# A change to a kernel

A Trainium2 kernel in raw Bass. Each change is traced through the code before it is run; then its result is given, and at the end why.

## The inputs

The reference program's inputs, by name, type and shape:

~~~text
x: float32 [4, 512, 512]
ctx_512: float32 [4, 512, 128]
mask_SxS2_bk1: bool [512, 512]
mask_BxS2_bf0: bool [4, 512]
g_xattn: float32 [1]
g_ffn: float32 [1]
L0_xattn_Wq: float32 [128, 128]
L0_xattn_bq: float32 [128]
L0_xattn_Wk: float32 [128, 128]
L0_xattn_bk: float32 [128]
L0_ffn_w_gate: float32 [2048, 512]
L0_ffn_w_up: float32 [2048, 512]
L0_ffn_w_down: float32 [512, 2048]
~~~

## The kernel

This version passes the check below. Parts that the changes do not touch are left out, as marked.

~~~python
from contextlib import ExitStack
import numpy as np
import concourse.bass as bass
from concourse import mybir
F32 = mybir.dt.float32
F16 = mybir.dt.float16
BF16 = mybir.dt.bfloat16
U8 = mybir.dt.uint8
ALU = mybir.AluOpType
ACT = mybir.ActivationFunctionType
AX = mybir.AxisListType
P = 128
B, S, D = 4, 512, 512
H = 128
I = 2048
TILES = S // P
T = B * TILES
KD = D // P
KI = I // P
NC = I // 512
CH = KD * 512
NH = 4
WARM = 8
EPS_LN = 1e-5
EPS_Q = 1e-5
QMAX = 127.0
LOW = 1536.0
ROUND = 1.5 * 2.0 ** 23
MAGIC = ROUND + float(0x6600)
MASKED = -1.5e35
NEG = -3.4028234663852886e38
SCALING = float(H) ** -0.5
GROUPS = [(0, 2), (2, 4), (4, 8), (8, 12), (12, 16)]
# ... lines 34 to 37 left out
def flamingo_block(nc, x, ctxT, attn_mask, pad_mask, gains, wqT, wkT, biases, w_gate, w_up, w_down, out):
    stack = ExitStack()
    with stack:
        def sb(name, shape, dt=F32):
            return stack.enter_context(nc.sbuf_tensor(name, shape, dt))
        def pb(name, shape, dt=F32):
            return stack.enter_context(nc.psum_tensor(name, shape, dt))
        def sem(name):
            return stack.enter_context(nc.semaphore(name))
# ... lines 47 to 63 left out
        nround_c = sb("nround_c", [P, 1])
# ... lines 65 to 105 left out
        inv2 = sb("inv2", [P, T])
        out_scale = sb("out_scale", [P, T])
        xqT = sb("xqT", [P, 2, TILES, KD, P], BF16)
        hid = sb("hid", [P, NH, I])
# ... lines 110 to 116 left out
        pA = pb("pA", [P, 512])
        pT16 = [p[:, :].bitcast(F16).rearrange("p (k t) -> p k t", t=P) for p in pT]
        pA16 = pA[:, :].bitcast(F16).rearrange("p (k t) -> p k t", t=P)
        first_banks = [pA, pT[0], pT[1], pU[0]]
# ... lines 121 to 144 left out
        down_k_done = sem("down_k_done")
        w_round_pool = sem("w_round_pool")
        w_round_dve = sem("w_round_dve")
        w_ready = sem("w_ready")
        q_done = sem("q_done")
        k_done = sem("k_done")
        q_ready = sem("q_ready")
# ... lines 152 to 158 left out
        scored = sem("scored")
# ... lines 160 to 186 left out
        xqT_ready = sem("xqT_ready")
# ... lines 188 to 194 left out
        inv2_ready = sem("inv2_ready")
        oscale_ready = sem("oscale_ready")
        hq_act = sem("hq_act")
        hq_dve = sem("hq_dve")
        hidT_done = sem("hidT_done")
        hidT_ready = sem("hidT_ready")
        down_half = sem("down_half")
        final_ready = sem("final_ready")
        HQ_BY = ["VA" if t < TILES or t % TILES == 1 or t == T - 1 else "AA" for t in range(T)]
        def hq_count(who, t, h):
            return "".join(HQ_BY)[:2 * t + h + 1].count(who)
        stages = [stage_a, stage_b, stage_a]
        ternary = [gate_w, up_w, down_w]
        w_dram = [w_gate, w_up, w_down]
        ABS_BY = ["AVAA", "AVAV", "AVAV"]
        ROUND_BY = ["VPVP", "PPPP", "PPPP"]
        def count(table, who, m, n):
            return "".join(table)[:NC * m + n + 1].count(who)
        block = stack.enter_context(nc.Block())
        @block.sync
        def _(sp):
            def load_x(g):
                t0, t1 = GROUPS[g]
                b, j0, j1 = t0 // TILES, t0 % TILES, (t1 - 1) % TILES + 1
                if b >= 2:
                    sp.wait_ge(w_ready, NC + b - 1)
                dst = x01[:, t0:t1, :] if b < 2 else x23[:, t0 - 2 * TILES:t1 - 2 * TILES, :]
                src = x[b, j0 * P:j1 * P, :].rearrange("(j p) d -> p j d", p=P)
                sp.dma_start(dst, src).then_inc(x_loaded[g], 16)
            def load_ctx(b):
                if b >= 2:
                    sp.wait_ge(k_done, b - 1)
                sp.dma_start(ctx_s[:, b % 2, :], ctxT[b]).then_inc(ctx_loaded[b], 16)
            def load_w(m, n):
                if m == 2:
                    sp.wait_ge(w_ready, n + 1)
                sp.dma_start(stages[m][:, n, :], w_dram[m][n]).then_inc(w_loaded[NC * m + n], 16)
            def store(t):
                sp.wait_ge(final_ready, t + 1)
                b, j = divmod(t, TILES)
                sp.dma_start(out[b, j * P:(j + 1) * P, :], xt(t)).then_inc(stored, 16)
            load_ctx(0)
            load_x(0)
            sp.dma_start(pad_u8, pad_mask.broadcast_to([P, B * S])).then_inc(mask_loaded, 16)
            sp.dma_start(attn_u8, attn_mask).then_inc(mask_loaded, 16)
            load_w(0, 0)
            load_w(0, 1)
# ... lines 242 to 254 left out
            for t in range(T):
                store(t)
            sp.wait_ge(stored, 16 * T)
        @block.gpsimd
        def _(pool):
            def pad_mask_bias(b0, b1):
                pool.tensor_scalar(pad_bias[:, b0:b1, :], pad_u8[:, b0 * S:b1 * S].rearrange("p (b t) -> p b t", t=S),
                                   MASKED, 1.0, ALU.mult, ALU.mult).then_inc(bias_made, 1)
            def attn_mask_bias(j0, j1):
                pool.tensor_scalar(attn_bias[:, j0:j1, :], attn_u8[:, j0 * S:j1 * S].rearrange("p (j t) -> p j t", t=S),
                                   MASKED, 1.0, ALU.mult, ALU.mult).then_inc(bias_made, 1)
            def mask(t):
                b, j = divmod(t, TILES)
                if t >= 2:
                    pool.wait_ge(masked, t - 1)
                pool.tensor_tensor(mask_bias[:, t % 2, :], attn_bias[:, j, :], pad_bias[:, b, :], ALU.add)\
                    .then_inc(mask_ready, 1)
            def rstd(g):
                t0, t1 = GROUPS[g]
                pool.wait_ge(stats1_done, t1)
                pool.tensor_scalar(ve1[:, t0:t1], mv1[:, t0:t1, 1], EPS_LN, 1.0, ALU.add, ALU.mult)\
                    .then_inc(ve1_done, 1)
                pool.wait_ge(ve1_done, g + 1)
                pool.tensor_tensor(rstd1[:, t0:t1], ve1[:, t0:t1], halves[:, 1:2].broadcast_to([P, t1 - t0]),
                                   ALU.pow).then_inc(rstd1_ready, 1)
            def residual1(t):
                probs_t = probs[:, t % TILES, :]
                pool.wait_ge(rgate_ready, group_of(t) + 1)
                pool.tensor_scalar(probs_t, probs_t, rgate[:, t:t + 1], 1.0, ALU.mult, ALU.mult).then_inc(gated, 1)
                pool.wait_ge(gated, t - TILES + 1)
                pool.tensor_tensor(xt(t), probs_t, xt(t), ALU.add).then_inc(x2_pool, 1)
            def std2(p):
                t0, t1 = pair(p)
                pool.wait_ge(stats2_done, t1)
                pool.tensor_scalar(ve2[:, t0:t1], mv2[:, t0:t1, 1], EPS_LN, 1.0, ALU.add, ALU.mult)\
                    .then_inc(ve2_done, 1)
                pool.wait_ge(ve2_done, p + 1)
                pool.tensor_tensor(sd2[:, t0:t1], ve2[:, t0:t1], halves[:, 0:1].broadcast_to([P, 2]),
                                   ALU.pow).then_inc(std2_ready, 1)
                pool.tensor_tensor(rs2[:, t0:t1], ve2[:, t0:t1], halves[:, 1:2].broadcast_to([P, 2]),
                                   ALU.pow).then_inc(std2_ready, 1)
            def centre(t):
                pool.wait_ge(stats2_done, t + 1)
                pool.tensor_scalar(probs[:, t % TILES, :], xt(t), mv2[:, t, 0:1], -1.0, ALU.subtract, ALU.mult)\
                    .then_inc(xm_pool, 1)
            def quantise_x(t):
                pool.wait_ge(ninv1_ready, t // 2 + 1)
                pool.wait_ge(xm_pool, t - TILES + 1)
                pool.tensor_scalar(probs[:, t % TILES, :], probs[:, t % TILES, :], ninv1[:, t:t + 1], MAGIC,
                                   ALU.mult, ALU.add).then_inc(xq_pool, 1)
            def gate_scales(p):
                t0, t1 = pair(p)
                pool.wait_ge(den1_done, p + 1)
                pool.wait_ge(std2_ready, 2 * p + 2)
                pool.tensor_tensor(xs[:, t0:t1], den1[:, t0:t1], rs2[:, t0:t1], ALU.mult).then_inc(xs_done, 1)
                if p == 0:
                    pool.wait_ge(ws127_done, 1)
                pool.wait_ge(xs_done, p + 1)
                pool.tensor_scalar(act_g[:, t0:t1], xs[:, t0:t1], ws127[:, 0:1], 1.0, ALU.mult, ALU.mult)\
                    .then_inc(act_g_ready, 1)
            def up_scales(p):
                t0, t1 = pair(p)
                if p == 0:
                    pool.wait_ge(ws127_done, 2)
                pool.tensor_scalar(act_u[:, t0:t1], xs[:, t0:t1], ws127[:, 1:2], 1.0, ALU.mult, ALU.mult)\
                    .then_inc(act_u_done, 1)
                pool.wait_ge(act_u_done, p + 1)
                pool.tensor_scalar(act_e[:, t0:t1], act_u[:, t0:t1], 1.0 / EPS_Q, 1.0, ALU.mult, ALU.mult)\
                    .then_inc(act_e_ready, 1)
            def weight_round(m, n):
                pool.wait_ge(winv_done, m + 1)
                pool.tensor_scalar(stages[m][:, n, :], stages[m][:, n, :], winv[:, m:m + 1], ROUND,
                                   ALU.mult, ALU.add).then_inc(w_round_pool, 1)
            def scale_out(t):
                if t == 0:
                    pool.wait_ge(down_k_done, 1)
                pool.wait_ge(den2_done, t + 1)
                pool.tensor_scalar(out_scale[:, t:t + 1], den2[:, t:t + 1], act_u[:, t:t + 1], down_k[:, :],
                                   ALU.mult, ALU.mult).then_inc(oscale_ready, 1)
            pool.memset(ones[:, :], 1.0).then_inc(consts, 1)
            pool.memset(round_c[:, :], ROUND).then_inc(consts, 1)
            pool.memset(nround_c[:, :], -ROUND).then_inc(consts, 1)
            pool.memset(magic_c[:, :], MAGIC).then_inc(consts, 1)
            pool.memset(halves[:, 0:1], 0.5).then_inc(consts, 1)
            pool.memset(halves[:, 1:2], -0.5).then_inc(consts, 1)
# ... lines 340 to 357 left out
            mask(3)
            rstd(1)
            std2(0)
            weight_round(0, 1)
            gate_scales(0)
            weight_round(0, 3)
            mask(4)
            mask(5)
            std2(1)
            gate_scales(1)
            for n in range(NC):
                weight_round(1, n)
            up_scales(0)
            up_scales(1)
            rstd(2)
            mask(6)
            mask(7)
            for n in range(NC):
                weight_round(2, n)
            scale_out(0)
            residual1(4)
            residual1(5)
            centre(4)
            centre(5)
            std2(2)
            residual1(6)
            residual1(7)
            scale_out(1)
            quantise_x(4)
            quantise_x(5)
            gate_scales(2)
            up_scales(2)
            centre(6)
            centre(7)
            std2(3)
            quantise_x(6)
            quantise_x(7)
            gate_scales(3)
            up_scales(3)
            scale_out(2)
            rstd(3)
            mask(8)
            mask(9)
            scale_out(3)
            for t in range(TILES, T):
                s, b = t % TILES, t // TILES
                a = TILES * (b + 1)
# ... lines 405 to 438 left out
        def _(act):
            def weight_abs(m, n):
                act.wait_ge(w_loaded[NC * m + n], 16)
                act.activation(ternary[m][:, n, :, :].rearrange("p k n -> p (k n)"), stages[m][:, n, :], ACT.Abs,
                               accum_out=abs_part[:, m, n:n + 1]).then_inc(abs_act, 1)
            def weight_sign(m, n):
                if ROUND_BY[m][n] == "P":
                    act.wait_ge(w_round_pool, count(ROUND_BY, "P", m, n))
                else:
                    act.wait_ge(w_round_dve, count(ROUND_BY, "V", m, n))
                act.activation(ternary[m][:, n, :, :].rearrange("p k n -> p (k n)"), stages[m][:, n, :], ACT.Sign,
                               bias=nround_c[:, :]).then_inc(w_ready, 1)
            def q_copy(b):
                act.wait_ge(q_done, b + 1)
                if b >= 2:
                    act.wait_ge(score_done, TILES * (b - 1))
                act.activation(qT[:, b % 2, :], pA[:, :], ACT.Identity, scale=SCALING, bias=bqs[:, :])\
                    .then_inc(q_ready, 1)
            def k_copy(b):
                act.wait_ge(k_done, b + 1)
                act.activation(kT[:, b % 2, :], pA[:, :], ACT.Identity, bias=bias_s[:, 1:2]).then_inc(k_ready, 1)
            def exp(t):
                act.wait_ge(negb_ready, group_of(t) + 1)
                act.activation(probs[:, t % TILES, :], probs[:, t % TILES, :], ACT.Exp, scale=rstd1[:, t:t + 1],
                               bias=negb[:, t:t + 1], accum_out=sums[:, t:t + 1]).then_inc(exp_done, 1)
            def centre(t):
                act.wait_ge(stats2_done, t + 1)
                act.activation(probs[:, t % TILES, :], xt(t), ACT.Identity, scale=-1.0,
                               bias=mv2[:, t, 0:1]).then_inc(xm_act, 1)
            def quantise_x(t):
                act.wait_ge(ninv1_ready, t // 2 + 1)
                act.activation(probs[:, t % TILES, :], probs[:, t % TILES, :], ACT.Identity,
                               scale=ninv1[:, t:t + 1], bias=magic_c[:, :]).then_inc(xq_act, 1)
            def silu(t, n):
                c = NC * t + n
                if n == 0:
                    if t % 2 == 0:
                        act.wait_ge(act_g_ready, t // 2 + 1)
                    if t >= NH:
                        act.wait_ge(hidT_done, 2 * (t - NH) + 2)
                    if t == NH - 1:
                        act.wait_ge(bias_made, 4)
                act.wait_ge(gate_done, c + 1)
                act.activation(hid[:, t % NH, n * 512:(n + 1) * 512], pG[n % 2][:, :], ACT.Silu,
                               scale=act_g[:, t:t + 1]).then_inc(silu_done, 1)
            def quantise_hidden(t, h):
                act.wait_ge(inv2_ready, t + 1)
                part = hid[:, t % NH, h * 1024:(h + 1) * 1024]
                act.activation(part, part, ACT.Identity, scale=inv2[:, t:t + 1], bias=magic_c[:, :])\
                    .then_inc(hq_act, 1)
            def copy_hiddenT(t, h):
                act.wait_ge(hidT_done, 2 * t + h + 1)
                if t:
                    act.wait_ge(down_half, 2 * (t - 1) + h + 1)
                act.activation(hidT[:, 8 * h:8 * h + 8, :], pT16[h], ACT.Copy, bias=-LOW).then_inc(hidT_ready, 1)
            act.dma_start(wq_s[:, :], wqT).then_inc(wq_loaded, 16)
            act.dma_start(bias_s[:, :], biases).then_inc(bias_loaded, 16)
# ... lines 496 to 500 left out
            q_copy(0)
            k_copy(0)
            weight_abs(0, 0)
            exp(0)
            exp(1)
            weight_abs(0, 2)
            centre(0)
            centre(1)
            weight_abs(0, 3)
            act.wait_ge(consts, 6)
            quantise_x(0)
            quantise_x(1)
            weight_sign(0, 0)
            exp(2)
            exp(3)
            weight_sign(0, 1)
            silu(0, 0)
            weight_sign(0, 2)
            silu(0, 1)
            weight_sign(0, 3)
            silu(0, 2)
            silu(0, 3)
            centre(2)
            centre(3)
            silu(1, 0)
            silu(1, 1)
            weight_abs(1, 0)
            silu(1, 2)
            silu(1, 3)
            quantise_x(2)
            quantise_x(3)
            weight_abs(1, 2)
            for n in range(NC):
                silu(2, n)
            q_copy(1)
            k_copy(1)
            for n in range(NC):
                weight_sign(1, n)
                silu(3, n)
            weight_abs(2, 0)
            weight_abs(2, 2)
            quantise_hidden(0, 1)
            quantise_hidden(1, 1)
            copy_hiddenT(0, 0)
            copy_hiddenT(0, 1)
            for n in range(NC):
                weight_sign(2, n)
            quantise_hidden(2, 1)
            copy_hiddenT(1, 0)
            for t in range(TILES, 2 * TILES):
                exp(t)
            copy_hiddenT(1, 1)
            q_copy(2)
            copy_hiddenT(2, 0)
            k_copy(2)
            quantise_hidden(3, 1)
            for t in range(TILES, T):
                s, b = t % TILES, t // TILES
                a = TILES * (b + 1)
# ... lines 560 to 562 left out
                if s == 3 and b + 2 < B:
                    q_copy(b + 2)
                silu(t, 1)
                if "A" == HQ_BY[t - 1][0]:
                    quantise_hidden(t - 1, 0)
                if s == 3 and b + 2 < B:
                    k_copy(b + 2)
# ... lines 570 to 582 left out
        def _(pe):
            def weight_sum(m):
                pe.wait_ge(abs_act, count(ABS_BY, "A", m, NC - 1))
                if "V" in ABS_BY[m]:
                    pe.wait_ge(abs_dve, count(ABS_BY, "V", m, NC - 1))
                if m:
                    pe.wait_ge(wsum_read, m)
                pe.matmul(pD[:, 0:NC], ones[:, :], abs_part[:, m, :], start=True, stop=True)\
                  .then_inc(wsum_done, 1)
            def project_q(b):
                pe.wait_ge(ctx_loaded[b], 16)
                pe.matmul(pA[:, :], wq_s[:, :], ctx_s[:, b % 2, :], start=True, stop=True).then_inc(q_done, 1)
            def project_k(b):
                pe.wait_ge(q_ready, b + 1)
                pe.matmul(pA[:, :], wk_s[:, :], ctx_s[:, b % 2, :], start=True, stop=True).then_inc(k_done, 1)
            def score(t, bank):
                b, j = divmod(t, TILES)
                pe.matmul(bank[:, :], qT[:, b % 2, j * P:(j + 1) * P], kT[:, b % 2, :], start=True, stop=True)\
                  .then_inc(score_done, 1)
            def transpose_x(p):
                if p < 2:
                    pe.wait_ge(xq_act, 2 * p + 2)
                else:
                    pe.wait_ge(xq_pool, 2 * p + 2 - TILES)
                for i in range(2):
                    halves16 = probs[:, (2 * p + i) % TILES, :].bitcast(F16)\
                        .rearrange("p (c two) -> p c two", two=2)
                    for k in range(KD):
                        ins = pe.transpose(pA16[:, KD * i + k, :], halves16[:, k * P:(k + 1) * P, 0], ident[:, :])
                ins.then_inc(xT_done, 1)
            def gate(t, n):
                c = NC * t + n
                if n == 0 and t % 2 == 0:
                    pe.wait_ge(xqT_ready, t // 2 + 1)
                if t == 0:
                    pe.wait_ge(w_ready, n + 1)
                if c >= 2:
                    pe.wait_ge(silu_done, c - 1)
                for k in range(KD):
# ... lines 622 to 624 left out
            def up(t, n):
                c = NC * t + n
                if t == 0:
                    pe.wait_ge(w_ready, NC + n + 1)
                if c >= 2:
                    pe.wait_ge(prod_done, c - 1)
                for k in range(KD):
                    ins = pe.matmul(pU[n % 2][:, :], xqT[:, t // TILES % 2, t % TILES, k, :], up_w[:, n, k, :],
                                    start=k == 0, stop=k == KD - 1)
                ins.then_inc(up_done, 1)
            def transpose_hidden(t, h):
                halves16 = hid[:, t % NH, :].bitcast(F16).rearrange("p (c two) -> p c two", two=2)
                if HQ_BY[t][h] == "A":
                    pe.wait_ge(hq_act, hq_count("A", t, h))
                else:
                    pe.wait_ge(hq_dve, hq_count("V", t, h))
                if t:
                    pe.wait_ge(hidT_ready, 2 * t + h - 1)
                for k in range(8):
                    c0 = (8 * h + k) * P
                    ins = pe.transpose(pT16[h][:, k, :], halves16[:, c0:c0 + P, 0], ident[:, :])
                ins.then_inc(hidT_done, 1)
            def down(t, quarter):
                if quarter == 0:
                    if t:
                        pe.wait_ge(final_ready, t)
                    else:
                        pe.wait_ge(w_ready, 3 * NC)
                if quarter % 2 == 0:
                    pe.wait_ge(hidT_ready, 2 * t + quarter // 2 + 1)
                for k in range(4 * quarter, 4 * quarter + 4):
                    ins = pe.matmul(pD[:, :], hidT[:, k, :], down_w[:, k // KD, k % KD, :],
                                    start=k == 0, stop=k == KI - 1)
                if quarter % 2 == 1:
                    ins.then_inc(down_half, 1)
# ... lines 660 to 669 left out
            pe.wait_ge(consts, 6)
            pe.wait_ge(ident_made, 3)
            pe.wait_ge(scored, 1)
            transpose_x(0)
            weight_sum(0)
            for n in range(NC):
                gate(0, n)
            for n in range(NC):
                gate(1, n)
            pe.wait_ge(xqT_ready, 1)
            transpose_x(1)
            weight_sum(1)
            for n in range(NC):
                gate(2, n)
            pe.wait_ge(xqT_ready, 2)
            project_q(1)
            project_k(1)
            for n in range(NC):
                if n == 0:
                    pe.wait_ge(scored, TILES)
                gate(3, n)
                up(0, n)
            weight_sum(2)
            pe.wait_ge(k_ready, 2)
            score(TILES, pA)
            for n in range(NC):
                up(1, n)
            pe.wait_ge(scored, TILES + 1)
            score(TILES + 1, pA)
            transpose_hidden(0, 0)
            transpose_hidden(0, 1)
            for n in range(NC):
                up(2, n)
            pe.wait_ge(scored, TILES + 2)
            score(TILES + 2, pA)
            for n in range(NC):
                up(3, n)
            pe.wait_ge(scored, TILES + 3)
            score(TILES + 3, pA)
            pe.wait_ge(wsum_read, 3)
            for q in range(4):
                down(0, q)
            transpose_hidden(1, 0)
            transpose_hidden(1, 1)
            for q in range(4):
                down(1, q)
            transpose_hidden(2, 0)
            pe.wait_ge(scored, 2 * TILES)
            project_q(2)
            transpose_hidden(2, 1)
            project_k(2)
            pe.wait_ge(k_ready, 3)
            transpose_x(2)
            pe.wait_ge(xqT_ready, 3)
            transpose_x(3)
            for t in range(TILES, T):
                s, b = t % TILES, t // TILES
# ... lines 727 to 747 left out
                if s == 0 and more:
                    pe.wait_ge(k_ready, b + 2)
                    pe.wait_ge(xqT_ready, 2 * b + (1 if b >= 2 else 2))
                    score(a, pA)
                if s == 1 and more:
                    pe.wait_ge(scored, a + 2)
                    score(a + 2, pA)
                if s == 3 and b + 2 < B:
                    pe.wait_ge(scored, a + TILES)
                    project_q(b + 2)
                down(t - 2, 0)
                gate(t, 1)
                up(t, 1)
                if s == 0 and b >= 2:
                    if more:
                        pe.wait_ge(scored, a + 1)
                    transpose_x(t // 2 + 1)
                if s == 3 and b + 2 < B:
# ... lines 766 to 769 left out
                if s == 0 and more:
                    pe.wait_ge(scored, a + 1)
                    pe.wait_ge(xqT_ready, 2 * b + 2)
                    score(a + 1, pA)
                if s == 1 and more:
# ... lines 775 to 795 left out
        def _(dve):
            def stats1(t0, t1):
                dve.wait_ge(x_loaded[group_of(t0)], 16)
                for t in range(t0, t1):
                    dve.bn_stats(st1[:, t, :], xt(t)).then_inc(stats1_part, 1)
                for t in range(t0, t1):
                    dve.wait_ge(stats1_part, t + 1)
                    dve.bn_aggr(mv1[:, t, :], st1[:, t, :]).then_inc(stats1_done, 1)
            def score(t, bank):
                dve.wait_ge(score_done, t + 1)
                dve.wait_ge(stats1_done, t + 1)
                if t >= TILES:
                    dve.wait_ge(xT_done, (t - TILES) // 2 + 1)
                dve.scalar_tensor_tensor(probs[:, t % TILES, :], xt(t), mv1[:, t, 0:1], bank[:, :],
                                         ALU.subtract, ALU.mult).then_inc(scored, 1)
                dve.wait_ge(scored, t + 1)
                dve.wait_ge(mask_ready, t + 1)
                dve.tensor_tensor_reduce(probs[:, t % TILES, :], probs[:, t % TILES, :], mask_bias[:, t % 2, :],
                                         1.0, NEG, ALU.add, ALU.max, mx[:, t:t + 1]).then_inc(masked, 1)
            def exp_bias(g):
                t0, t1 = GROUPS[g]
                dve.wait_ge(masked, t1)
                dve.wait_ge(rstd1_ready, g + 1)
                dve.scalar_tensor_tensor(negb[:, t0:t1], mx[:, t0:t1], -1.0, rstd1[:, t0:t1], ALU.mult, ALU.mult)\
                   .then_inc(negb_ready, 1)
            def gate_sums(g):
                t0, t1 = GROUPS[g]
                dve.wait_ge(exp_done, t1)
                dve.scalar_tensor_tensor(ssum[:, t0:t1], mx[:, t0:t1], MASKED / 2, sums[:, t0:t1],
                                         ALU.is_gt, ALU.mult).then_inc(ssum_done, 1)
                dve.wait_ge(ssum_done, g + 1)
                dve.reciprocal(rsum[:, t0:t1], ssum[:, t0:t1]).then_inc(rsum_done, 1)
                dve.wait_ge(rsum_done, g + 1)
                dve.tensor_scalar(rgate[:, t0:t1], rsum[:, t0:t1], tanh_g[:, 0:1], None, ALU.mult)\
                   .then_inc(rgate_ready, 1)
            def residual1(t):
                dve.wait_ge(rgate_ready, group_of(t) + 1)
                dve.scalar_tensor_tensor(xt(t), probs[:, t % TILES, :], rgate[:, t:t + 1], xt(t),
                                         ALU.mult, ALU.add).then_inc(x2_dve, 1)
            def stats2(t):
                if t < TILES:
                    dve.wait_ge(x2_dve, t + 1)
                else:
                    dve.wait_ge(x2_pool, t - TILES + 1)
                dve.bn_stats(st2[:, t, :], xt(t)).then_inc(stats2_part, 1)
                dve.wait_ge(stats2_part, t + 1)
                dve.bn_aggr(mv2[:, t, :], st2[:, t, :]).then_inc(stats2_done, 1)
            def absmax_x(t):
                if t < TILES:
                    dve.wait_ge(xm_act, t + 1)
                else:
                    dve.wait_ge(xm_pool, t - TILES + 1)
                dve.tensor_reduce(am1[:, t:t + 1], probs[:, t % TILES, :], AX.X, ALU.max, apply_absolute_value=True)\
                   .then_inc(am1_done, 1)
            def inverse_x(p):
                t0, t1 = pair(p)
                dve.wait_ge(am1_done, t1)
                dve.wait_ge(std2_ready, 2 * p + 1)
                dve.scalar_tensor_tensor(den1[:, t0:t1], sd2[:, t0:t1], QMAX * EPS_Q, am1[:, t0:t1],
                                         ALU.mult, ALU.add).then_inc(den1_done, 1)
                dve.wait_ge(den1_done, p + 1)
                dve.reciprocal(rec1[:, t0:t1], den1[:, t0:t1]).then_inc(rec1_done, 1)
                dve.wait_ge(rec1_done, p + 1)
                dve.tensor_scalar(ninv1[:, t0:t1], rec1[:, t0:t1], -QMAX, None, ALU.mult).then_inc(ninv1_ready, 1)
            def reciprocal_scale(p):
                t0, t1 = pair(p)
                dve.wait_ge(act_e_ready, p + 1)
                dve.reciprocal(rec_e[:, t0:t1], act_e[:, t0:t1]).then_inc(rec_e_done, 1)
            def copy_xT(p):
                b = p // 2
                dve.wait_ge(xT_done, p + 1)
                if b >= 2:
                    dve.wait_ge(up_done, NC * (TILES * (b - 2) + 2 * (p % 2) + 2))
                dve.tensor_scalar(xqT[:, b % 2, 2 * (p % 2):2 * (p % 2) + 2, :, :].rearrange("p j k t -> p (j k) t"),
                                  pA16, -LOW, None, ALU.add).then_inc(xqT_ready, 1)
            def product(t, n):
                c = NC * t + n
                dve.wait_ge(up_done, c + 1)
                dve.wait_ge(silu_done, c + 1)
                part = hid[:, t % NH, n * 512:(n + 1) * 512]
                dve.tensor_tensor(part, pU[n % 2][:, :], part, ALU.mult).then_inc(prod_done, 1)
            def absmax_hidden(t, h):
                dve.wait_ge(prod_done, NC * t + 2 * h + 2)
                dve.tensor_reduce(am2[:, t, h:h + 1], hid[:, t % NH, h * 1024:(h + 1) * 1024], AX.X, ALU.max,
                                  apply_absolute_value=True).then_inc(am2_part, 1)
            def inverse_hidden(t):
                dve.wait_ge(am2_part, 2 * t + 2)
                dve.tensor_tensor(am2m[:, t:t + 1], am2[:, t, 0:1], am2[:, t, 1:2], ALU.max).then_inc(am2_done, 1)
                dve.wait_ge(am2_done, t + 1)
                dve.wait_ge(rec_e_done, t // 2 + 1)
                dve.scalar_tensor_tensor(den2[:, t:t + 1], am2m[:, t:t + 1], 1.0 / QMAX, rec_e[:, t:t + 1],
                                         ALU.mult, ALU.add).then_inc(den2_done, 1)
                dve.wait_ge(den2_done, t + 1)
                dve.reciprocal(inv2[:, t:t + 1], den2[:, t:t + 1]).then_inc(inv2_ready, 1)
            def quantise_hidden(t, h):
                dve.wait_ge(inv2_ready, t + 1)
                part = hid[:, t % NH, h * 1024:(h + 1) * 1024]
                dve.tensor_scalar(part, part, inv2[:, t:t + 1], MAGIC, ALU.mult, ALU.add).then_inc(hq_dve, 1)
            def residual2(t):
                dve.wait_ge(down_half, 2 * t + 2)
                dve.wait_ge(oscale_ready, t + 1)
                dve.scalar_tensor_tensor(xt(t), pD[:, :], out_scale[:, t:t + 1], xt(t), ALU.mult, ALU.add)\
                   .then_inc(final_ready, 1)
            def weight_abs(m, n):
                dve.wait_ge(w_loaded[NC * m + n], 16)
                dve.tensor_reduce(abs_part[:, m, n:n + 1], stages[m][:, n, :], AX.X, ALU.add,
                                  apply_absolute_value=True).then_inc(abs_dve, 1)
            def weight_scale(m):
                dve.wait_ge(wsum_done, m + 1)
                dve.tensor_reduce(wsum[:, m:m + 1], pD[:, 0:NC], AX.X, ALU.add).then_inc(wsum_read, 1)
                dve.wait_ge(wsum_read, m + 1)
                dve.tensor_scalar(wscale[:, m:m + 1], wsum[:, m:m + 1], 1.0 / (D * I), EPS_Q, ALU.mult, ALU.add)\
# ... lines 908 to 913 left out
                else:
                    dve.tensor_scalar(down_k[:, :], wscale[:, 2:3], tanh_g[:, 1:2], None, ALU.mult)\
                       .then_inc(down_k_done, 1)
            def weight_round(m, n):
                dve.wait_ge(winv_done, m + 1)
                dve.tensor_scalar(stages[m][:, n, :], stages[m][:, n, :], winv[:, m:m + 1], ROUND,
                                  ALU.mult, ALU.add).then_inc(w_round_dve, 1)
            dve.wait_ge(bias_loaded, 16)
            dve.tensor_scalar(bqs[:, :], bias_s[:, 0:1], SCALING, None, ALU.mult).then_inc(bqs_done, 1)
            stats1(0, 2)
            score(0, first_banks[0])
            score(1, first_banks[1])
            exp_bias(0)
            stats1(2, 4)
            weight_abs(0, 1)
            dve.wait_ge(tanh_done, 1)
            gate_sums(0)
            residual1(0)
            residual1(1)
            stats2(0)
            stats2(1)
            score(2, first_banks[2])
            absmax_x(0)
            absmax_x(1)
            inverse_x(0)
            score(3, first_banks[3])
            exp_bias(1)
            weight_scale(0)
            weight_round(0, 0)
            copy_xT(0)
            weight_round(0, 2)
            gate_sums(1)
            residual1(2)
            residual1(3)
            stats2(2)
            stats2(3)
            weight_abs(1, 1)
            absmax_x(2)
            absmax_x(3)
            inverse_x(1)
            weight_abs(1, 3)
            copy_xT(1)
            weight_scale(1)
            stats1(4, 8)
            reciprocal_scale(0)
            reciprocal_scale(1)
            for n in range(NC):
                product(0, n)
                if n == 1:
                    absmax_hidden(0, 0)
            absmax_hidden(0, 1)
            inverse_hidden(0)
            quantise_hidden(0, 0)
            weight_abs(2, 1)
            weight_abs(2, 3)
            score(4, pA)
            for n in range(NC):
                product(1, n)
                if n == 1:
                    absmax_hidden(1, 0)
            absmax_hidden(1, 1)
            inverse_hidden(1)
            quantise_hidden(1, 0)
            weight_scale(2)
            score(5, pA)
            for n in range(NC):
                product(2, n)
                if n == 1:
                    absmax_hidden(2, 0)
            absmax_hidden(2, 1)
            inverse_hidden(2)
            quantise_hidden(2, 0)
            score(6, pA)
            for n in range(NC):
                product(3, n)
                if n == 1:
                    absmax_hidden(3, 0)
            absmax_hidden(3, 1)
            inverse_hidden(3)
            quantise_hidden(3, 0)
            score(7, pA)
            exp_bias(2)
            residual2(0)
            gate_sums(2)
            stats2(4)
            stats2(5)
            residual2(1)
# ... lines 1001 to 1013 left out
            for t in range(TILES, T):
# ... lines 1015 to 1019 left out
                if t > TILES:
                    residual2(t - 3)
                product(t, 0)
                if "V" == HQ_BY[t - 1][0] and t > TILES:
                    quantise_hidden(t - 1, 0)
                if more:
                    if s == 0:
# ... lines 1027 to 1067 left out
_TRANSPOSED = ("ctx_512", "L0_xattn_Wq", "L0_xattn_Wk", "L0_ffn_w_gate", "L0_ffn_w_up", "L0_ffn_w_down")
# ... lines 1069 to 1080 left out
_INS = ["x", "ctx_512", "mask_SxS2_bk1", "mask_BxS2_bf0", "gains", "L0_xattn_Wq", "L0_xattn_Wk", "biases",
        "L0_ffn_w_gate", "L0_ffn_w_up", "L0_ffn_w_down"]
def kernel(**inputs):
# ... lines 1084 to 1088 left out
    for name in _INS:
        a = np.ascontiguousarray(laid[name])
        arrays[f"in_{name}"] = a
        args.append(nc.dram_tensor(f"in_{name}", a.shape, mybir.dt.from_np(a.dtype), kind="ExternalInput").ap())
    out = nc.dram_tensor("out", (B, S, D), F32, kind="ExternalOutput").ap()
# ... lines 1094 to 1097 left out
~~~

## The check

Each version is built for the chip and then run in the instruction-level simulator with its race detector on. The run must end, and the outputs must be finite and agree with the reference within bounds. A version can fail by a data race, a semaphore race, a deadlock, NaN or inf, wrong values, a read of memory that it has not written, or a refusal by the build. The simulator fills memory that was never written with NaN and refuses most reads of bytes that still belong to an earlier tile. The race detector takes semaphore waits and drains, with what follows from them, as order. Queue order serves between TensorE's matmuls and transposes, except in the row-tile case below; on another engine it does not order a compute instruction's write after an earlier compute instruction's read, whatever the distance. It also counts as data races, when nothing orders them, two engines on one PSUM bank and 32-partition quadrant, reads included; two matmuls from different row tiles of one tiling mode into one bank and quadrant; and two Pool instructions in which different Q7 cores both read or both write the same 16 partitions, the cores being counted from each operand's start partition. A wait on an engine's compute instruction covers its earlier compute instructions. Most reads of SBUF or PSUM bytes last written under another tensor's name are refused, padding included.

## Change 1, to the kernel above

~~~diff
--- before.py
+++ after.py
@@ -145,7 +145,9 @@
         down_k_done = sem("down_k_done")
         w_round_pool = sem("w_round_pool")
         w_round_dve = sem("w_round_dve")
-        w_ready = sem("w_ready")
+        w_upper = sem("w_upper")
+        w_ready_act = sem("w_ready_act")
+        w_ready_dve = sem("w_ready_dve")
         q_done = sem("q_done")
         k_done = sem("k_done")
         q_ready = sem("q_ready")
@@ -196,18 +198,25 @@
         oscale_ready = sem("oscale_ready")
         hq_act = sem("hq_act")
         hq_dve = sem("hq_dve")
+        hq_pool = sem("hq_pool")
         hidT_done = sem("hidT_done")
         hidT_ready = sem("hidT_ready")
         down_half = sem("down_half")
         final_ready = sem("final_ready")
-        HQ_BY = ["VA" if t < TILES or t % TILES == 1 or t == T - 1 else "AA" for t in range(T)]
+        HQ_BY = ["AP" if t < TILES else "VA" if t % TILES == 1 or t == T - 1 else "AA" for t in range(T)]
         def hq_count(who, t, h):
             return "".join(HQ_BY)[:2 * t + h + 1].count(who)
         stages = [stage_a, stage_b, stage_a]
         ternary = [gate_w, up_w, down_w]
         w_dram = [w_gate, w_up, w_down]
-        ABS_BY = ["AVAA", "AVAV", "AVAV"]
-        ROUND_BY = ["VPVP", "PPPP", "PPPP"]
+        ABS_BY = ["AAAA", "AVAA", "AAAA"]
+        ROUND_BY = ["PPPV", "PVPP", "PPPP"]
+        SIGN_BY = ["VAVA", "VVAA", "AAAA"]
+        def wait_ternary(engine, m, n):
+            if SIGN_BY[m][n] == "A":
+                engine.wait_ge(w_ready_act, count(SIGN_BY, "A", m, n))
+            else:
+                engine.wait_ge(w_ready_dve, count(SIGN_BY, "V", m, n))
         def count(table, who, m, n):
             return "".join(table)[:NC * m + n + 1].count(who)
         block = stack.enter_context(nc.Block())
@@ -217,7 +226,7 @@
                 t0, t1 = GROUPS[g]
                 b, j0, j1 = t0 // TILES, t0 % TILES, (t1 - 1) % TILES + 1
                 if b >= 2:
-                    sp.wait_ge(w_ready, NC + b - 1)
+                    wait_ternary(sp, 1, b - 2)
                 dst = x01[:, t0:t1, :] if b < 2 else x23[:, t0 - 2 * TILES:t1 - 2 * TILES, :]
                 src = x[b, j0 * P:j1 * P, :].rearrange("(j p) d -> p j d", p=P)
                 sp.dma_start(dst, src).then_inc(x_loaded[g], 16)
@@ -227,7 +236,7 @@
                 sp.dma_start(ctx_s[:, b % 2, :], ctxT[b]).then_inc(ctx_loaded[b], 16)
             def load_w(m, n):
                 if m == 2:
-                    sp.wait_ge(w_ready, n + 1)
+                    wait_ternary(sp, 0, n)
                 sp.dma_start(stages[m][:, n, :], w_dram[m][n]).then_inc(w_loaded[NC * m + n], 16)
             def store(t):
                 sp.wait_ge(final_ready, t + 1)
@@ -331,6 +340,10 @@
                 pool.wait_ge(den2_done, t + 1)
                 pool.tensor_scalar(out_scale[:, t:t + 1], den2[:, t:t + 1], act_u[:, t:t + 1], down_k[:, :],
                                    ALU.mult, ALU.mult).then_inc(oscale_ready, 1)
+            def quantise_hidden(t, h):
+                pool.wait_ge(inv2_ready, t + 1)
+                part = hid[:, t % NH, h * 1024:(h + 1) * 1024]
+                pool.tensor_scalar(part, part, inv2[:, t:t + 1], MAGIC, ALU.mult, ALU.add).then_inc(hq_pool, 1)
             pool.memset(ones[:, :], 1.0).then_inc(consts, 1)
             pool.memset(round_c[:, :], ROUND).then_inc(consts, 1)
             pool.memset(nround_c[:, :], -ROUND).then_inc(consts, 1)
@@ -358,31 +371,37 @@
             mask(3)
             rstd(1)
             std2(0)
+            weight_round(0, 0)
             weight_round(0, 1)
             gate_scales(0)
-            weight_round(0, 3)
+            weight_round(0, 2)
             mask(4)
             mask(5)
             std2(1)
+            weight_round(1, 0)
+            weight_round(1, 2)
+            weight_round(1, 3)
             gate_scales(1)
-            for n in range(NC):
-                weight_round(1, n)
             up_scales(0)
             up_scales(1)
             rstd(2)
             mask(6)
-            mask(7)
             for n in range(NC):
                 weight_round(2, n)
+            mask(7)
             scale_out(0)
+            quantise_hidden(0, 1)
+            scale_out(1)
+            quantise_hidden(1, 1)
             residual1(4)
             residual1(5)
+            scale_out(2)
+            quantise_hidden(2, 1)
             centre(4)
             centre(5)
             std2(2)
             residual1(6)
             residual1(7)
-            scale_out(1)
             quantise_x(4)
             quantise_x(5)
             gate_scales(2)
@@ -390,15 +409,15 @@
             centre(6)
             centre(7)
             std2(3)
+            scale_out(3)
+            quantise_hidden(3, 1)
             quantise_x(6)
             quantise_x(7)
             gate_scales(3)
             up_scales(3)
-            scale_out(2)
             rstd(3)
             mask(8)
             mask(9)
-            scale_out(3)
             for t in range(TILES, T):
                 s, b = t % TILES, t // TILES
                 a = TILES * (b + 1)
@@ -447,7 +466,7 @@
                 else:
                     act.wait_ge(w_round_dve, count(ROUND_BY, "V", m, n))
                 act.activation(ternary[m][:, n, :, :].rearrange("p k n -> p (k n)"), stages[m][:, n, :], ACT.Sign,
-                               bias=nround_c[:, :]).then_inc(w_ready, 1)
+                               bias=nround_c[:, :]).then_inc(w_ready_act, 1)
             def q_copy(b):
                 act.wait_ge(q_done, b + 1)
                 if b >= 2:
@@ -501,59 +520,61 @@
             q_copy(0)
             k_copy(0)
             weight_abs(0, 0)
+            weight_abs(0, 1)
             exp(0)
             exp(1)
             weight_abs(0, 2)
+            weight_abs(0, 3)
             centre(0)
             centre(1)
-            weight_abs(0, 3)
+            exp(2)
+            exp(3)
             act.wait_ge(consts, 6)
+            weight_abs(1, 0)
             quantise_x(0)
             quantise_x(1)
-            weight_sign(0, 0)
-            exp(2)
-            exp(3)
             weight_sign(0, 1)
+            weight_abs(1, 2)
+            weight_abs(1, 3)
             silu(0, 0)
-            weight_sign(0, 2)
             silu(0, 1)
             weight_sign(0, 3)
+            centre(2)
+            centre(3)
             silu(0, 2)
             silu(0, 3)
-            centre(2)
-            centre(3)
+            weight_abs(2, 0)
+            weight_sign(1, 2)
             silu(1, 0)
             silu(1, 1)
-            weight_abs(1, 0)
+            quantise_x(2)
+            quantise_x(3)
             silu(1, 2)
             silu(1, 3)
-            quantise_x(2)
-            quantise_x(3)
-            weight_abs(1, 2)
+            weight_abs(2, 1)
+            weight_sign(1, 3)
+            q_copy(1)
+            weight_abs(2, 2)
+            k_copy(1)
+            weight_abs(2, 3)
             for n in range(NC):
                 silu(2, n)
-            q_copy(1)
-            k_copy(1)
+            quantise_hidden(0, 0)
             for n in range(NC):
-                weight_sign(1, n)
                 silu(3, n)
-            weight_abs(2, 0)
-            weight_abs(2, 2)
-            quantise_hidden(0, 1)
-            quantise_hidden(1, 1)
+                weight_sign(2, n)
             copy_hiddenT(0, 0)
             copy_hiddenT(0, 1)
-            for n in range(NC):
-                weight_sign(2, n)
-            quantise_hidden(2, 1)
+            quantise_hidden(1, 0)
             copy_hiddenT(1, 0)
+            copy_hiddenT(1, 1)
             for t in range(TILES, 2 * TILES):
                 exp(t)
-            copy_hiddenT(1, 1)
+            quantise_hidden(2, 0)
             q_copy(2)
             copy_hiddenT(2, 0)
             k_copy(2)
-            quantise_hidden(3, 1)
+            quantise_hidden(3, 0)
             for t in range(TILES, T):
                 s, b = t % TILES, t // TILES
                 a = TILES * (b + 1)
@@ -615,7 +636,7 @@
                 if n == 0 and t % 2 == 0:
                     pe.wait_ge(xqT_ready, t // 2 + 1)
                 if t == 0:
-                    pe.wait_ge(w_ready, n + 1)
+                    wait_ternary(pe, 0, n)
                 if c >= 2:
                     pe.wait_ge(silu_done, c - 1)
                 for k in range(KD):
@@ -625,7 +646,7 @@
             def up(t, n):
                 c = NC * t + n
                 if t == 0:
-                    pe.wait_ge(w_ready, NC + n + 1)
+                    wait_ternary(pe, 1, n)
                 if c >= 2:
                     pe.wait_ge(prod_done, c - 1)
                 for k in range(KD):
@@ -636,8 +657,10 @@
                 halves16 = hid[:, t % NH, :].bitcast(F16).rearrange("p (c two) -> p c two", two=2)
                 if HQ_BY[t][h] == "A":
                     pe.wait_ge(hq_act, hq_count("A", t, h))
+                elif HQ_BY[t][h] == "V":
+                    pe.wait_ge(hq_dve, hq_count("V", t, h))
                 else:
-                    pe.wait_ge(hq_dve, hq_count("V", t, h))
+                    pe.wait_ge(hq_pool, hq_count("P", t, h))
                 if t:
                     pe.wait_ge(hidT_ready, 2 * t + h - 1)
                 for k in range(8):
@@ -645,11 +668,10 @@
                     ins = pe.transpose(pT16[h][:, k, :], halves16[:, c0:c0 + P, 0], ident[:, :])
                 ins.then_inc(hidT_done, 1)
             def down(t, quarter):
-                if quarter == 0:
-                    if t:
-                        pe.wait_ge(final_ready, t)
-                    else:
-                        pe.wait_ge(w_ready, 3 * NC)
+                if t == 0:
+                    wait_ternary(pe, 2, quarter)
+                elif quarter == 0:
+                    pe.wait_ge(final_ready, t)
                 if quarter % 2 == 0:
                     pe.wait_ge(hidT_ready, 2 * t + quarter // 2 + 1)
                 for k in range(4 * quarter, 4 * quarter + 4):
@@ -670,56 +692,70 @@
             pe.wait_ge(consts, 6)
             pe.wait_ge(ident_made, 3)
             pe.wait_ge(scored, 1)
+            weight_sum(0)
             transpose_x(0)
-            weight_sum(0)
-            for n in range(NC):
-                gate(0, n)
+            gate(0, 0)
+            gate(0, 1)
+            weight_sum(1)
+            gate(0, 2)
+            gate(0, 3)
+            pe.wait_ge(xqT_ready, 1)
+            transpose_x(1)
             for n in range(NC):
                 gate(1, n)
-            pe.wait_ge(xqT_ready, 1)
-            transpose_x(1)
-            weight_sum(1)
-            for n in range(NC):
-                gate(2, n)
+                up(0, n)
             pe.wait_ge(xqT_ready, 2)
             project_q(1)
+            gate(2, 0)
+            up(1, 0)
             project_k(1)
-            for n in range(NC):
-                if n == 0:
-                    pe.wait_ge(scored, TILES)
-                gate(3, n)
-                up(0, n)
+            gate(2, 1)
+            up(1, 1)
             weight_sum(2)
             pe.wait_ge(k_ready, 2)
-            score(TILES, pA)
-            for n in range(NC):
-                up(1, n)
-            pe.wait_ge(scored, TILES + 1)
-            score(TILES + 1, pA)
+            score(4, pA)
+            gate(2, 2)
+            up(1, 2)
+            gate(2, 3)
+            up(1, 3)
+            pe.wait_ge(scored, 5)
+            score(5, pA)
+            gate(3, 0)
+            up(2, 0)
             transpose_hidden(0, 0)
+            gate(3, 1)
+            up(2, 1)
+            pe.wait_ge(scored, 6)
+            score(6, pA)
             transpose_hidden(0, 1)
-            for n in range(NC):
-                up(2, n)
-            pe.wait_ge(scored, TILES + 2)
-            score(TILES + 2, pA)
-            for n in range(NC):
-                up(3, n)
-            pe.wait_ge(scored, TILES + 3)
-            score(TILES + 3, pA)
+            gate(3, 2)
+            up(2, 2)
+            gate(3, 3)
+            up(2, 3)
+            pe.wait_ge(scored, 7)
+            score(7, pA)
+            up(3, 0)
+            up(3, 1)
+            transpose_hidden(1, 0)
             pe.wait_ge(wsum_read, 3)
-            for q in range(4):
-                down(0, q)
-            transpose_hidden(1, 0)
+            down(0, 0)
+            down(0, 1)
+            up(3, 2)
+            down(0, 2)
             transpose_hidden(1, 1)
-            for q in range(4):
-                down(1, q)
-            transpose_hidden(2, 0)
+            down(0, 3)
+            up(3, 3)
             pe.wait_ge(scored, 2 * TILES)
             project_q(2)
-            transpose_hidden(2, 1)
+            down(1, 0)
+            down(1, 1)
             project_k(2)
+            transpose_hidden(2, 0)
+            down(1, 2)
+            down(1, 3)
             pe.wait_ge(k_ready, 3)
             transpose_x(2)
+            transpose_hidden(2, 1)
             pe.wait_ge(xqT_ready, 3)
             transpose_x(3)
             for t in range(TILES, T):
@@ -918,6 +954,15 @@
                 dve.wait_ge(winv_done, m + 1)
                 dve.tensor_scalar(stages[m][:, n, :], stages[m][:, n, :], winv[:, m:m + 1], ROUND,
                                   ALU.mult, ALU.add).then_inc(w_round_dve, 1)
+            def weight_ternary(m, n):
+                chunk = ternary[m][:, n, :, :].rearrange("p k n -> p (k n)")
+                if ROUND_BY[m][n] == "P":
+                    dve.wait_ge(w_round_pool, count(ROUND_BY, "P", m, n))
+                else:
+                    dve.wait_ge(w_round_dve, count(ROUND_BY, "V", m, n))
+                dve.tensor_scalar(chunk, stages[m][:, n, :], ROUND, 1.0, ALU.subtract, ALU.min).then_inc(w_upper, 1)
+                dve.wait_ge(w_upper, count(SIGN_BY, "V", m, n))
+                dve.tensor_scalar(chunk, chunk, -1.0, None, ALU.max).then_inc(w_ready_dve, 1)
             dve.wait_ge(bias_loaded, 16)
             dve.tensor_scalar(bqs[:, :], bias_s[:, 0:1], SCALING, None, ALU.mult).then_inc(bqs_done, 1)
             stats1(0, 2)
@@ -925,76 +970,76 @@
             score(1, first_banks[1])
             exp_bias(0)
             stats1(2, 4)
-            weight_abs(0, 1)
+            score(2, first_banks[2])
             dve.wait_ge(tanh_done, 1)
             gate_sums(0)
             residual1(0)
             residual1(1)
             stats2(0)
             stats2(1)
-            score(2, first_banks[2])
+            score(3, first_banks[3])
+            exp_bias(1)
             absmax_x(0)
             absmax_x(1)
             inverse_x(0)
-            score(3, first_banks[3])
-            exp_bias(1)
             weight_scale(0)
-            weight_round(0, 0)
+            weight_round(0, 3)
+            weight_ternary(0, 0)
+            gate_sums(1)
             copy_xT(0)
-            weight_round(0, 2)
-            gate_sums(1)
             residual1(2)
             residual1(3)
             stats2(2)
             stats2(3)
             weight_abs(1, 1)
+            weight_ternary(0, 2)
+            weight_scale(1)
             absmax_x(2)
             absmax_x(3)
             inverse_x(1)
-            weight_abs(1, 3)
+            weight_round(1, 1)
+            weight_ternary(1, 0)
+            weight_ternary(1, 1)
             copy_xT(1)
-            weight_scale(1)
             stats1(4, 8)
             reciprocal_scale(0)
             reciprocal_scale(1)
-            for n in range(NC):
-                product(0, n)
-                if n == 1:
-                    absmax_hidden(0, 0)
+            product(0, 0)
+            product(0, 1)
+            absmax_hidden(0, 0)
+            product(0, 2)
+            product(0, 3)
             absmax_hidden(0, 1)
             inverse_hidden(0)
-            quantise_hidden(0, 0)
-            weight_abs(2, 1)
-            weight_abs(2, 3)
+            product(1, 0)
+            product(1, 1)
+            weight_scale(2)
+            absmax_hidden(1, 0)
             score(4, pA)
-            for n in range(NC):
-                product(1, n)
-                if n == 1:
-                    absmax_hidden(1, 0)
+            product(1, 2)
+            product(1, 3)
             absmax_hidden(1, 1)
             inverse_hidden(1)
-            quantise_hidden(1, 0)
-            weight_scale(2)
             score(5, pA)
-            for n in range(NC):
-                product(2, n)
-                if n == 1:
-                    absmax_hidden(2, 0)
+            product(2, 0)
+            product(2, 1)
+            absmax_hidden(2, 0)
+            score(6, pA)
+            product(2, 2)
+            product(2, 3)
             absmax_hidden(2, 1)
             inverse_hidden(2)
-            quantise_hidden(2, 0)
-            score(6, pA)
-            for n in range(NC):
-                product(3, n)
-                if n == 1:
-                    absmax_hidden(3, 0)
+            score(7, pA)
+            exp_bias(2)
+            product(3, 0)
+            product(3, 1)
+            absmax_hidden(3, 0)
+            product(3, 2)
+            gate_sums(2)
+            residual2(0)
+            product(3, 3)
             absmax_hidden(3, 1)
             inverse_hidden(3)
-            quantise_hidden(3, 0)
-            score(7, pA)
-            exp_bias(2)
-            residual2(0)
-            gate_sums(2)
             stats2(4)
             stats2(5)
             residual2(1)
~~~

### Trace

1. Hunks in order.
- Semaphores: `w_ready` becomes `w_upper`, `w_ready_act`, `w_ready_dve`; `hq_pool` is added.
- Tables `HQ_BY`, `ABS_BY`, `ROUND_BY` change; `SIGN_BY` and `wait_ternary` are new.
- SP: `load_x` and `load_w` waits.
- Pool: new `quantise_hidden` on `hid`; `weight_round`, `mask(7)` and `scale_out` move.
- ACT: `weight_sign` increments `w_ready_act`; its prologue is reordered.
- PE: waits in `gate`, `up`, `down`, `transpose_hidden`; its prologue is reordered (pA, pD, pT, pU, pG).
- DVE: new `weight_ternary` (reads `stages`, writes `ternary`); its prologue is reordered.

2. Semaphore names and counts. DVE issues `weight_ternary` for (0,0), (0,2), (1,0), (1,1). `SIGN_BY = ["VAVA", "VVAA", "AAAA"]` gives V counts 1, 2, 3, 4, the same order. ACT signs (0,1), (0,3), (1,2), (1,3), (2,0..3) get A counts 1 to 8, the issue order. `count` is defined after `wait_ternary`, but it is looked up only when called, inside the block. Counts agree.

3. Rounds. Pool issues (0,0), (0,1), (0,2), (1,0), (1,2), (1,3), (2,0..3), which are P counts 1 to 10 under `["PPPV", "PVPP", "PPPP"]`. DVE issues (0,3) as V count 1 and (1,1) as V count 2. `weight_sign(0, 3)` waits `w_round_dve` >= 1 and `weight_ternary(1, 1)` waits >= 2. Both agree.

4. Abs sums. ACT issues (0,0..3), (1,0), (1,2), (1,3), (2,0..3), so `weight_sum` waits for 4, 7, 11. DVE gives one `abs_dve` for (1,1), and `weight_sum(1)` waits for 1. Right.

5. Is `weight_ternary` legal and ordered? The operands are SBUF with immediates. The first instruction writes `chunk` and increments `w_upper`; the second waits `w_upper` at its own count before reading `chunk`. The Trainium skill warns that program order alone leaves a same-engine read after a write stale on VectorE; the wait closes that. ACT's earlier Abs output into the same `ternary` chunk is ordered through `abs_act`, `wsum_done`, `winv_done`, `w_round_pool`.

6. Stage reuse. `load_w(2, n)` overwrites `stage_a` chunk n after `wait_ternary(sp, 0, n)`: DVE 1, ACT 1, DVE 2, ACT 2 for n = 0..3. The second DVE instruction's completion covers the earlier reader. `load_x` for b = 2, 3 waits DVE 3, 4, the consumers of chunks (1,0), (1,1). No race there.

7. The removed `pe.wait_ge(scored, TILES)` protected pU[0], the bank of `score(3, first_banks[3])`. Does `up(0, 0)` now race with that read? PE waits `pe.wait_ge(xqT_ready, 1)` first, and `copy_xT(0)` follows `score(3, ...)` on DVE, so that increment covers the read.

8. Question: does the new PE prologue still meet ACT's order? PE now runs
`weight_sum(0)`, `transpose_x(0)`, `gate(0, 0)`, `gate(0, 1)`, `weight_sum(1)`, `gate(0, 2)`, `gate(0, 3)`, `pe.wait_ge(xqT_ready, 1)`, `transpose_x(1)`, then `gate(1, n)`, `up(0, n)`.
First trips: `transpose_x(0)` waits `xq_act` >= 2, met by ACT's `quantise_x(0)`, `quantise_x(1)`, which precede every silu. `gate(0, 0)` waits `xqT_ready` >= 1 and `w_ready_dve` >= 1. DVE gives both from `weight_ternary(0, 0)` and `copy_xT(0)`.

9. Can PE get past `gate(0, 3)`? `weight_sum(1)` needs `abs_act` 7, and ACT issues `weight_abs(1, 3)` before `silu(0, 0)`; `abs_dve` 1 comes after `stats2(3)`, whose inputs need only `exp(3)`, earlier on ACT. `gate(0, 2)` needs `w_ready_dve` 2, whose round is Pool's third, and `silu_done` 1. `gate(0, 3)` needs `w_ready_act` 2 and `silu_done` 2. ACT issues `silu(0, 0)`, `silu(0, 1)`, `weight_sign(0, 3)` before anything dependent on later gates. PE therefore arrives at `transpose_x(1)`.

10. At `transpose_x(1)`, p = 1 < 2, so the wait is `pe.wait_ge(xq_act, 2 * p + 2)`, value 4. Only ACT's `quantise_x` increments `xq_act`; after t = 0, 1 it stands at 2. The missing two come from `quantise_x(2)` and `quantise_x(3)`.

11. ACT after `silu(0, 3)` runs `weight_abs(2, 0)`, `weight_sign(1, 2)`, `silu(1, 0)`, `silu(1, 1)`, and only then `quantise_x(2)`, `quantise_x(3)`. In `silu(1, 0)`, c = 4, so `act.wait_ge(gate_done, c + 1)` asks for 5. Gates (0,0) to (0,3) supply 4; the fifth is `gate(1, 0)`, which PE issues after `transpose_x(1)`. The Trainium skill states that each engine has its own instruction stream, and that ScalarE is strict FIFO while TensorE only pulls weight loads ahead, with matmuls in program order. Neither queue can pass its blocked wait.

12. Could the unseen tail of `gate` (lines 622 to 624) raise `gate_done` more than once a call? The increment is left out, but `silu` reads bank `pG[n % 2]` at count c + 1 per chunk, which fits one per call, as printed for `up_done`. The base had `gate(1, n)` before `transpose_x(1)` and `silu(1, *)` before `quantise_x(2)`, so the cycle is new: PE needs `xq_act` 4, ACT needs `gate_done` 5.

13. Other engines cannot break it. DVE stops at `copy_xT(1)` on `xT_done` 2, which is `transpose_x(1)` itself. Pool never increments `xq_act` or `gate_done`. SP carries only loads and stores.

14. Remaining places, briefly. Pool's `quantise_hidden(t, 1)` for t = 0..3 gives `hq_pool` 1 to 4, matching `hq_count("P", t, 1)`, and ACT's halves give `hq_act` 1 to 4. `down(0, quarter)` waits A counts 5 to 8. All of that lies beyond the stall. Nothing found on the route to it is unordered.

15. Weighing. The printed lines close a two-engine cycle that holds on every schedule: PE at `transpose_x(1)` and ACT at `silu(1, 0)`. No race or illegal operand was found ahead of it. The forecast is a deadlock early in the prologue, before any output is stored.

Verdict before the run: it deadlocks (chance of passing: 2 in 100).

### Result

The version deadlocked.

~~~text
DeadlockException: Deadlock detected!
simulate(): machine quiescent with 71 timeline(s) still parked — deadlock:
  core 0 I-198: parked on SemWait { wait: SyncWait { sync_type: semaphore, id: 150, ant_name: Some("stats1_done"), wait_mode: sem_ge_imm, wait_value: Some(8), wait_reg: None }, receive_overhead_ns: 35 }
  core 0 I-2450: parked on SemWait { wait: SyncWait { sync_type: semaphore, id: 182, ant_name: Some("xT_done"), wait_mode: sem_ge_imm, wait_value: Some(2), wait_reg: None }, receive_overhead_ns: 7 }
[cut]
~~~

## Trying a fix

Steps 10 to 13 found this: `xT_done` 2 parks DVE, `stats1_done` 8 parks Pool's `rstd(2)`; the message is cut. ACT must quantise tiles 2, 3 before `silu(1, 0)`. Separately, the new `HQ_BY[3][0] == "A"` makes ACT's loop repeat `quantise_hidden(3, 0)`; it needs DVE's `t > TILES` guard.

~~~diff
--- before.py
+++ after.py
@@ -546,8 +546,8 @@
             weight_abs(2, 0)
             weight_sign(1, 2)
+            quantise_x(2)
+            quantise_x(3)
             silu(1, 0)
             silu(1, 1)
-            quantise_x(2)
-            quantise_x(3)
             silu(1, 2)
             silu(1, 3)
@@ -585,5 +585,5 @@
                     q_copy(b + 2)
                 silu(t, 1)
-                if "A" == HQ_BY[t - 1][0]:
+                if "A" == HQ_BY[t - 1][0] and t > TILES:
                     quantise_hidden(t - 1, 0)
                 if s == 3 and b + 2 < B:
~~~

`quantise_x(2)` needs `ninv1_ready` 2, reached from `centre(2)`, `centre(3)` and Pool's `std2(1)` with no later gate. `xq_act` then reaches 4, PE passes `transpose_x(1)`, and `gate(1, 0)` releases `silu(1, 0)`. The guard keeps `hq_act` at 4 after the prologue. The printed prologue then runs through on paper; the left-out loop and SP lines could still hide a stall or race, yet a pass is likelier. Chance of passing: 80 in 100.

The patched version passed the check.

The run confirms both edits together: the prologue finishes and the values agree. Neither hunk was run alone, so the guard is not proven by itself, and the patched version was not run on a chip. The patch cures the fault and keeps the change. It gives up issuing `silu(1, 0)` and `silu(1, 1)` before the wait for `ninv1_ready` 2. "ACT must quantise" is too strong: `gate(1, 0)` and `gate(1, 1)` ahead of `transpose_x(1)` would also break the cycle.

## Why change 1 failed

The rule comes from the code's waits and the Trainium skill: ScalarE is strict FIFO and TensorE's matmuls keep program order, so two waits on two engines are never met when the increment that each needs stands behind the other wait. Before the change, PE's `gate(1, n)` ahead of `transpose_x(1)` made the ACT order safe. A chip would hang too.

Each half also has to be issued once. In change 1, ACT's prologue and ACT's loop both issue `quantise_hidden(3, 0)`; before it, `HQ_BY[3]` was "VA", so ACT's loop skipped that half.

The trace in hindsight. Steps 10 and 11 decided it, and step 13 holds for DVE.

Step 14 is false where it says "ACT's halves give `hq_act` 1 to 4". With `HQ_BY[3]` now "AP", `if "A" == HQ_BY[t - 1][0]:` also fires at t = 4, so tiles 0 to 3 give five increments. That half is quantised again, and from then on `hq_act` runs one ahead of the counts that `hq_count("A", t, h)` gives, so a wait on it can be met one instruction early. No run showed this fault alone; the patched version removes it with `and t > TILES`.

Step 12 rested on the left-out `gate` tail, which the result supports; step 6 assumes that `x23` shares memory with the stages, which no printed line shows.

To carry over. When one engine's prologue is reordered, check that each moved wait's increments are issued on the other engine ahead of anything waiting for work now placed behind it. When an ownership table such as `HQ_BY` changes, re-evaluate every loop test on it at the first trip.
